# A change to a kernel

A Trainium2 kernel in Tile for eight cores. Each change is traced through the code before it is run; then its result is given, and at the end why.

## The inputs

From the reference program:

~~~python
kernel_name = 'mk_decoder_preln_d1_seqx_r8_758483'
~~~

The reference program's inputs, by name, type and shape, before any split over the cores:

~~~text
x: bfloat16 [16, 56, 128]
ctx_768: bfloat16 [16, 1500, 96]
L0_attn_W_qkv: bfloat16 [128, 384]
L0_attn_b_qkv: bfloat16 [384]
L0_attn_W_out: bfloat16 [128, 128]
L0_attn_b_out: bfloat16 [128]
L0_xattn_Wq: bfloat16 [128, 1024]
L0_xattn_Wkv: bfloat16 [96, 2048]
L0_xattn_Wproj: bfloat16 [1024, 128]
L0_xattn_bproj: bfloat16 [128]
L0_ffn_gate_w: bfloat16 [8, 128]
L0_ffn_ln_gamma: bfloat16 [128]
L0_ffn_ln_beta: bfloat16 [128]
L0_ffn_fc1s: bfloat16 [8, 512, 128]
L0_ffn_b1s: bfloat16 [8, 512]
L0_ffn_fc2s: bfloat16 [8, 128, 512]
L0_ffn_b2s: bfloat16 [8, 128]
~~~

## The kernel

This version passes the check below.

~~~python
import numpy as np
import ml_dtypes
import concourse.bass as bass
from concourse import mybir
F32 = mybir.dt.float32
BF = mybir.dt.bfloat16
FH = mybir.dt.float16
ALU = mybir.AluOpType
ACTF = mybir.ActivationFunctionType
AX = mybir.AxisListType
ENG = mybir.EngineType
EPS = 1e-5
ALL = [list(range(8))]
TIE = 2.0 ** -37
def input_shard_spec():
    m = ("core_a", "core_b", "hbm")
    return {
        "x": (m, None, None),
        "ctx_768": (m, None, None),
        "L0_xattn_Wq": (None, m),
        "L0_xattn_Wproj": (m, None),
        "L0_ffn_fc1s": (m, None, None),
        "L0_ffn_fc2s": (m, None, None),
        "L0_ffn_b1s": (m, None),
    }
def _consts():
    p = np.arange(128)
    c = np.zeros((128, 24), np.float32)
    for j in range(4):
        c[:, j] = ((p // 8) % 4 == j)
    c[:, 4] = p < 127
    c[:, 5] = p == 127
    c[:, 6] = p % 64 < 56
    for e in range(8):
        c[:, 8 + e] = ((p < 24) & (p % 8 == e)) | (p == 56) | (p == 57)
        c[:, 16 + e] = -1.0 * ((p >= 32) & (p < 56) & ((p - 32) % 8 == e))
    t = np.arange(896)
    idx = np.stack([-(t // 128) * 128 * TIE, -(t % 128) * TIE]).astype(ml_dtypes.bfloat16)
    own = np.zeros((8, 2, 128), np.float32)
    for r in range(8):
        i = 112 * r + np.where(p < 64, np.minimum(p, 55), 56 + np.minimum(p - 64, 55))
        own[r, 0], own[r, 1] = (i // 128) * 128 * TIE, (i % 128) * TIE
    own = np.repeat(own[:, :, None, :], 8, axis=2).astype(ml_dtypes.bfloat16)
    eo = np.zeros((128, 2, 56), np.float16)
    for b in range(2):
        for s in range(56):
            eo[64 * b + s, s % 2, 28 * b + s // 2] = 1
    return c, idx, own, eo
def kernel(tc, ins, outs):
    nc = tc.nc
    V, S, G, T, SY = nc.vector, nc.scalar, nc.gpsimd, nc.tensor, nc.sync
    out = outs[0]
    ins = {k: v[tuple(slice(None) for _ in v.shape)] for k, v in ins.items()}
    cnp, inp, onp, enp = _consts()
    ctab = nc.inline_tensor(cnp, name="ctab")
    itab = nc.inline_tensor(inp, name="itab")
    otab = nc.inline_tensor(onp, name="otab")
    etab = nc.inline_tensor(enp.reshape(128, 112), name="etab")
    with tc.sbuf_pool(name="sb", bufs=1) as sb, tc.psum_pool(name="ps", bufs=1) as ps, \
            tc.manual_schedule(engines={ENG.PE, ENG.DVE, ENG.Activation, ENG.SP, ENG.Pool}):
        def t(shape, dt, name, tag=None, bufs=None):
            return sb.tile(shape, dt, name=name, tag=tag or name, bufs=bufs or 1)
        def psS(name, shape=(128, 2, 512), dt=F32):
            return ps.tile(list(shape), dt, name=name, tag="S", bufs=2)
        def psO(i, name, shape=(128, 512), dt=F32):
            return ps.tile(list(shape), dt, name=name, tag=f"O{i}", bufs=1)
        def psM(shape, dt, name):
            return ps.tile(shape, dt, name=name, tag="M", bufs=2)
        def gather(dst, src):
            with tc.collective(replica_groups=ALL, shared_outs=[dst], sems=1) as cc:
                (rv,) = cc.sems
                cc.remote_dma_broadcast_einops(dst, src, remote_sem=rv, repeat="R p f -> S p R f")
                cc.wait_inc(rv, 16, acquire=[dst])
        xs = t([128, 128], BF, "xs")
        xflat = ins["x"].rearrange("b s d -> (b s) d")
        V.memset(xs[96:128, :], 0.0)
        SY.dma_start(xs[0:64, :], xflat[0:64])
        S.dma_start(xs[64:120, :], xflat[56:112])
        cst = t([128, 24], F32, "cst")
        SY.dma_start(cst[:], ctab[:, :])
        wqkv = t([128, 384], BF, "wqkv")
        S.dma_start(wqkv[:], ins["L0_attn_W_qkv"][:, :])
        wq2 = t([128, 128], BF, "wq2")
        SY.dma_start(wq2[:], ins["L0_xattn_Wq"][:, :])
        wp2 = t([128, 128], BF, "wp2")
        SY.dma_start(wp2[:], ins["L0_xattn_Wproj"][:, :])
        S.preload_act_table(ACTF.Exp)
        ident = t([128, 128], BF, "ident")
        V.memset(ident[:], 1.0)
        rows = t([3, 128], BF, "rows")
        rowp = t([1, 256], BF, "rowp")
        G.affine_select(out=ident[:], in_=ident[:], pattern=[[-1, 128]], compare_op=ALU.is_equal, fill=0.0, base=0, channel_multiplier=1)
        G.dma_start(rows[:], ins["L0_attn_b_qkv"].rearrange("(a b) -> a b", a=3))
        y1 = [t([125, 12, 97], BF, f"y{b}") for b in range(2)]
        G.memset(y1[0][:, :, 96:97], 1.0)
        P1 = t([128, 904], BF, "P1")
        G.memset(P1[:, 896:904], 1.0)
        pid = G.partition_id()
        identh = t([128, 128], FH, "identh")
        mhalf = t([128, 1], F32, "mhalf")
        V.memset(mhalf[:], -0.5)
        ones1 = t([1, 128], BF, "ones1")
        V.memset(ones1[:], 1.0)
        v9 = t([128, 16, 9], FH, "v9")
        V.memset(v9[:], 0.0)
        V.memset(v9[0:56, :, 8:9], 1.0)
        V.memset(v9[64:120, :, 8:9], 1.0)
        oT = t([96, 16, 2, 64], FH, "oT")
        V.memset(oT[:, :, :, 56:64], 0.0)
        V.tensor_copy(identh[:], ident[:])
        wout = t([128, 128], BF, "wout")
        ysrc = [ins["ctx_768"][b].rearrange("(p t) c -> p t c", t=12) for b in range(2)]
        SY.dma_start(y1[0][0:112, :, 0:96], ysrc[0][0:112])
        SY.dma_start(y1[0][112:125, :, 0:96], ysrc[0][112:125])
        SY.dma_start(wout[:], ins["L0_attn_W_out"][:, :])
        f1 = t([128, 4, 128], BF, "f1")
        SY.dma_start(f1[:], ins["L0_ffn_fc1s"][0].rearrange("(c p) d -> p c d", p=128))
        f2 = t([128, 512], BF, "f2")
        SY.dma_start(f2[:], ins["L0_ffn_fc2s"][0])
        rows2 = t([2, 128], BF, "rows2")
        SY.dma_start(rows2[0:1, :], ins["L0_ffn_ln_gamma"].unsqueeze(0))
        SY.dma_start(rows2[1:2, :], ins["L0_ffn_ln_beta"].unsqueeze(0))
        g8 = t([8, 128], BF, "g8")
        SY.dma_start(g8[:], ins["L0_ffn_gate_w"][:, :])
        b1r = t([1, 512], BF, "b1r")
        SY.dma_start(b1r[:], ins["L0_ffn_b1s"])
        wk2 = t([96, 128], BF, "wk2")
        wv2 = t([96, 128], BF, "wv2")
        def norm(src, tag):
            st = t([128, 6], F32, tag + "st")
            mv = t([128, 2], F32, tag + "mv")
            ve = t([128, 1], F32, tag + "ve")
            rs = t([128, 1], F32, tag + "rs")
            V.bn_stats(st[:], src)
            V.bn_aggr(mv[:], st[:])
            V.tensor_scalar(ve[:], mv[:, 1:2], EPS, None, op0=ALU.add)
            G.tensor_tensor(rs[:], ve[:], mhalf[:], ALU.pow)
            xn = t([128, 128], FH, tag + "xn")
            V.tensor_scalar(xn[:], src, mv[:, 0:1], rs[:], op0=ALU.subtract, op1=ALU.mult)
            return xn
        xn = norm(xs[:], "l1")
        G.dma_start(wk2[:], ins["L0_xattn_Wkv"][:, bass.ds(pid * 128, 128)])
        G.dma_start(wv2[:], ins["L0_xattn_Wkv"][:, bass.ds(pid * 128 + 1024, 128)])
        G.dma_start(rowp[:, 0:128], ins["L0_attn_b_out"].unsqueeze(0))
        G.dma_start(rowp[:, 128:256], ins["L0_xattn_bproj"].unsqueeze(0))
        pr = psS("pr", (128, 3), BF)
        T.transpose(pr[:], rows[:], ident[0:3, 0:3])
        cols = t([128, 5], F32, "cols")
        S.copy(cols[:, 0:3], pr[:])
        cq = t([128, 1], F32, "cq")
        S.activation(cq[:], cols[:, 0:1], ACTF.Copy, scale=cst[:, 3:4])
        pt = psM([128, 128], FH, "pt1")
        T.transpose(pt[:], xn[:], identh[:])
        xnT = t([128, 128], FH, "xnT")
        V.tensor_copy(xnT[:], pt[:])
        pq_ = psM([128, 128], F32, "pq_")
        T.matmul(pq_[:], lhsT=wqkv[:, 0:128], rhs=xnT[:], start=True, stop=True)
        pk_ = psO(0, "pk_", (128, 128))
        T.matmul(pk_[:], lhsT=wqkv[:, 128:256], rhs=xnT[:], start=True, stop=True)
        pq2 = psO(1, "pq2", (128, 128))
        T.matmul(pq2[:], lhsT=wqkv[:, 0:128], rhs=xnT[:], start=True, stop=True)
        pv = psM([128, 128], F32, "pv")
        T.matmul(pv[:], lhsT=xnT[:], rhs=wqkv[:, 256:384], start=True, stop=True)
        qm = t([128, 3, 128], FH, "qm")
        qm3 = t([128, 128], FH, "qm3")
        kT = t([128, 128], FH, "kT")
        V.scalar_tensor_tensor(out=qm[:], in0=pq_[:].unsqueeze(1).to_broadcast([128, 3, 128]), scalar=cols[:, 0:1],
                               in1=cst[:, 0:3].unsqueeze(2).to_broadcast([128, 3, 128]), op0=ALU.add, op1=ALU.mult)
        S.activation(kT[:], pk_[:], ACTF.Identity, bias=cols[:, 1:2])
        S.activation(qm3[:], pq2[:], ACTF.Identity, scale=cst[:, 3:4], bias=cq[:])
        V.tensor_scalar(v9[:, :, 0:8], pv[:].rearrange("p (h d) -> p h d", d=8), cst[:, 6:7], None, op0=ALU.mult)
        for half in range(2):
            s1 = psS(f"s1{half}")
            for g2 in range(2):
                g = half * 2 + g2
                gr = slice(32 * g, 32 * g + 32)
                for b in range(2):
                    T.matmul(s1[64 * b:64 * b + 64, g2, 0:168].rearrange("p (j q) -> p j q", j=3),
                             lhsT=kT[gr, 64 * b:64 * b + 64], rhs=qm[gr, :, 64 * b:64 * b + 56], start=True, stop=True)
                    T.matmul(s1[64 * b:64 * b + 64, g2, 168:224],
                             lhsT=kT[gr, 64 * b:64 * b + 64], rhs=qm3[gr, 64 * b:64 * b + 56], start=True, stop=True)
            S.activation(P1[:, half * 448:half * 448 + 448].rearrange("p (g c) -> p g c", g=2), s1[:, :, 0:224], ACTF.Exp)
        pw = psM([128, 3, 128], BF, "pw")
        T.transpose(pw[:, 0, :], wq2[:], ident[:])
        T.transpose(pw[:, 1, 0:96], wk2[:], ident[0:96, 0:96])
        T.transpose(pw[:, 2, 0:96], wv2[:], ident[0:96, 0:96])
        wT = t([128, 3, 128], BF, "wT")
        V.tensor_copy(wT[:, 0, :], pw[:, 0, :])
        V.tensor_copy(wT[:, 1:3, 0:96], pw[:, 1:3, 0:96])
        pam = [psO(i, f"pam{i}") for i in range(2)]
        aw = t([128, 2, 96], FH, "aw")
        mw = t([96, 2, 128], FH, "mw")
        for i in range(2):
            r = slice(64 * i, 64 * i + 64)
            T.matmul(pam[i][:, 0:96], lhsT=wT[r, 0, :], rhs=wT[r, 1, 0:96], start=True, stop=True)
        for i in range(2):
            r = slice(64 * i, 64 * i + 64)
            T.matmul(pam[i][0:96, 128:256], lhsT=wT[r, 2, 0:96], rhs=wp2[r, :], start=True, stop=True)
        V.tensor_copy(aw[:, 0, :], pam[0][:, 0:96])
        V.tensor_copy(aw[:, 1, :], pam[1][:, 0:96])
        S.copy(mw[:, 0, :], pam[0][0:96, 128:256])
        S.copy(mw[:, 1, :], pam[1][0:96, 128:256])
        awa = t([128, 8, 192], FH, "awa")
        mwa = t([96, 8, 256], FH, "mwa")
        gather(awa[:], aw[:].rearrange("p a c -> p (a c)"))
        gather(mwa[:], mw[:].rearrange("p a c -> p (a c)"))
        G.memset(y1[1][:, :, 95:97], 1.0)
        SY.dma_start(y1[1][0:112, :, 0:96], ysrc[1][0:112])
        SY.dma_start(y1[1][112:125, :, 0:96], ysrc[1][112:125])
        o1 = psM([128, 16, 9], F32, "o1")
        for h in range(16):
            for b in range(2):
                T.matmul(o1[64 * b:64 * b + 64, h, :], lhsT=P1[64 * b:64 * b + 64, h * 56:h * 56 + 64],
                         rhs=v9[64 * b:64 * b + 64, h, :], start=True, stop=True)
        yT = [t([96, 12, 128], BF, f"yT{b}") for b in range(2)]
        def ytrans(b, eng):
            py = psS(f"py{b}", (96, 2, 8, 128), BF)
            for k in range(12):
                T.transpose(py[:, k // 6, k % 6, 0:125], y1[b][:, k, 0:96], ident[0:125, 0:125])
            (eng.copy if eng is S else eng.tensor_copy)(yT[b][:, :, 0:125].rearrange("p (a k) c -> p a k c", a=2), py[:, :, 0:6, 0:125])
        ytrans(0, S)
        rc1 = t([128, 16], F32, "rc1")
        V.reciprocal(rc1[:], o1[:, :, 8])
        on1 = t([128, 16, 8], FH, "on1")
        V.tensor_tensor(on1[:], o1[:, :, 0:8], rc1[:].unsqueeze(2).to_broadcast([128, 16, 8]), ALU.mult)
        pa = psM([128, 128], FH, "pa")
        T.transpose(pa[:], on1[:].rearrange("p h d -> p (h d)"), identh[:])
        aT = t([128, 128], FH, "aT")
        V.tensor_scalar(aT[:], pa[:], cols[:, 2:3], float(1.0 / np.sqrt(128.0)), op0=ALU.add, op1=ALU.mult)
        po = psM([128, 128], F32, "po")
        T.matmul(po[:], lhsT=ones1[:], rhs=rowp[:, 0:128], start=True, stop=False)
        T.matmul(po[:], lhsT=aT[:], rhs=wout[:], start=False, stop=True)
        x1 = t([128, 128], F32, "x1")
        V.tensor_tensor(x1[:], po[:], xs[:], ALU.add)
        C1 = t([128, 128], FH, "C1")
        G.affine_select(out=C1[:], in_=ident[:], pattern=[[0, 128]], compare_op=ALU.not_equal, fill=-1.0, base=-127, channel_multiplier=1)
        identf = t([128, 128], F32, "identf")
        G.tensor_copy(identf[:], ident[:])
        e127 = t([1, 128], BF, "e127")
        G.memset(e127[:], 0.0)
        G.memset(e127[:, 127:128], 1.0)
        xn2 = norm(x1[:], "l2")
        LW = t([128, 128], FH, "LW")
        fT = t([128, 1024], FH, "fT")
        fraw = t([128, 512], BF, "fraw")
        fw = t([128, 8, 1024], FH, "fw")
        pf = psS("pf", (128, 2, 1024), BF)
        for c in range(4):
            T.transpose(pf[:, 0, 128 * c:128 * c + 128], f1[:, c, :], ident[:])
        for c in range(4):
            T.transpose(pf[:, 1, 128 * c:128 * c + 128], f2[:, 128 * c:128 * c + 128], ident[:])
        S.copy(fraw[:], pf[:, 0, 0:512])
        S.copy(fT[:, 512:1024], pf[:, 1, 0:512])
        pr2 = psO(0, "pr2", (128, 2), BF)
        T.transpose(pr2[:], rows2[:], ident[0:2, 0:2])
        S.copy(cols[:, 3:5], pr2[:])
        gm = t([8, 1], F32, "gm")
        gc = t([8, 128], F32, "gc")
        gT = t([128, 8], F32, "gT")
        pt2 = psM([128, 128], FH, "pt2")
        T.transpose(pt2[:], xn2[:], identh[:])
        xn2T = t([128, 128], FH, "xn2T")
        V.tensor_copy(xn2T[:], pt2[:])
        ytrans(1, S)
        qT = [[t([96, 448], FH, f"qT{b}{i}") for i in range(2)] for b in range(2)]
        for b in range(2):
            for i in range(2):
                pq = psM([96, 448], F32, f"pq{b}{i}") if b == 0 else psO(i, f"pq{b}{i}", (96, 448))
                for k in range(8):
                    h = 8 * i + k
                    T.matmul(pq[:, k * 56:k * 56 + 56], lhsT=awa[:, h // 2, 96 * (h % 2):96 * (h % 2) + 96],
                             rhs=xn2T[:, 64 * b:64 * b + 56], start=True, stop=True)
                if b == 0 and i == 1:
                    S.copy(qT[b][i][:], pq[:])
                else:
                    V.tensor_copy(qT[b][i][:], pq[:])
        V.tensor_scalar(LW[:], C1[:], cols[:, 3:4], None, op0=ALU.mult)
        V.tensor_copy(LW[:, 127:128], cols[:, 4:5])
        b2r = t([1, 1024], BF, "b2r")
        SY.dma_start(b2r[:], ins["L0_ffn_b2s"].rearrange("e d -> (e d)").unsqueeze(0))
        EO = t([128, 112], FH, "EO")
        SY.dma_start(EO[:], etab[:, :])
        spa = t([64, 8, 112], BF, "spa")
        G.memset(spa[0:32], 0.0)
        G.memset(spa[32:64], 1.0)
        SY.dma_start(spa[56:58].rearrange("p r f -> p (r f)"), itab[:, :])
        sel = t([64, 8, 128], BF, "sel")
        G.tensor_copy(sel[:], cst[0:64, 8:16].unsqueeze(2).to_broadcast([64, 8, 128]))
        G.dma_start(sel[58:60].rearrange("p a b -> p (a b)"), otab[bass.ds(pid, 1)].rearrange("r i e f -> (r i) (e f)"))
        EF = t([128, 112], F32, "EF")
        G.tensor_copy(EF[:], EO[:])
        hs = [t([128, 4, 2, 64], FH, f"hs{i}") for i in range(3)]
        for i in range(3):
            G.memset(hs[i][:, :, :, 56:64], 0.0)
        def side(i):
            if i == 3:
                pf3 = psM([128, 512], F32, "pf3")
                T.matmul(pf3[:], lhsT=LW[:], rhs=fraw[:], start=True, stop=False)
                T.matmul(pf3[:], lhsT=e127[:], rhs=b1r[:], start=False, stop=True)
                V.tensor_copy(fT[:, 0:512], pf3[:])
                gather(fw[:], fT[:])
                V.reduce_sum(gm[:], g8[:], axis=AX.X)
                V.tensor_scalar(gm[:], gm[:], 1.0 / 128.0, None, op0=ALU.mult)
                V.tensor_scalar(gc[:], g8[:], gm[:], None, op0=ALU.subtract)
            elif i == 6:
                pgc = psM([128, 8], F32, "pgc")
                T.transpose(pgc[:], gc[:], identf[0:8, 0:8])
                V.tensor_copy(gT[:], pgc[:])
        on = [t([128, 7, 96], FH, f"on{b}") for b in range(2)]
        rc = [[t([128, 4 - i], F32, f"rc{b}{i}") for i in range(2)] for b in range(2)]
        oo = {}
        Ps = {}
        def smm(b, k):
            s2 = psS(f"s2{b}_{k}")
            for i in range(2):
                T.matmul(s2[0:125, i, 0:448], lhsT=yT[b][:, k, 0:125], rhs=qT[b][i][:], start=True, stop=True)
            P = t([125, 896], BF, f"P{b}_{k}", tag="P", bufs=6)
            S.activation(P[:].rearrange("p (a c) -> p a c", a=2), s2[0:125, :, 0:448], ACTF.Exp, scale=0.125)
            Ps[b, k] = P
        def pvmm(b, k):
            if k == 0:
                oo[b] = [psO(i, f"oo{b}{i}") for i in range(2)]
            P = Ps.pop((b, k))
            for j in range(7):
                bank, col = (0, j) if j < 4 else (1, j - 4)
                T.matmul(oo[b][bank][:, col * 97:col * 97 + 97], lhsT=P[:, 128 * j:128 * j + 128], rhs=y1[b][:, k, :],
                         start=(k == 0 and j in (0, 4)), stop=(k == 11), skip_group_check=True)
        def normalize(b):
            for i, lo, n in ((0, 0, 4), (1, 4, 3)):
                o3 = oo[b][i][:, 0:97 * n].rearrange("p (j c) -> p j c", c=97)
                V.reciprocal(rc[b][i][:], o3[:, :, 96])
                V.tensor_tensor(on[b][:, lo:lo + n, :], o3[:, :, 0:96], rc[b][i][:].unsqueeze(2).to_broadcast([128, n, 96]), ALU.mult)
        pend = []
        for i in range(24):
            b, k = divmod(i, 12)
            smm(b, k)
            pend.append((b, k))
            lag = 2 if i < 12 else 4
            while len(pend) > lag:
                pvmm(*pend.pop(0))
                if pend[0] == (1, 0):
                    normalize(0)
            side(i)
        for bk in pend:
            pvmm(*bk)
        S.preload_act_table(ACTF.Gelu_apprx_tanh)
        pot0 = psM([96, 896], FH, "pot0")
        for j in range(7):
            T.transpose(pot0[:, 128 * j:128 * j + 128], on[0][:, j, :], identh[:])
        S.copy(oT[:, :, 0, 0:56], pot0[:].rearrange("p (h s) -> p h s", s=56))
        normalize(1)
        pota = psM([96, 512], FH, "pota")
        for j in range(4):
            T.transpose(pota[:, 128 * j:128 * j + 128], on[1][:, j, :], identh[:])
        V.tensor_copy(oT[:, 0:9, 1, 0:56], pota[:, 0:504].rearrange("p (h s) -> p h s", s=56))
        potb = psS("potb", (96, 512), FH)
        for j in range(3, 7):
            T.transpose(potb[:, 128 * j - 384:128 * j - 256], on[1][:, j, :], identh[:])
        S.copy(oT[:, 9:16, 1, 0:56], potb[:, 120:512].rearrange("p (h s) -> p h s", s=56))
        px = psM([128, 128], F32, "px")
        T.matmul(px[:], lhsT=ones1[:], rhs=rowp[:, 128:256], start=True, stop=False)
        for h in range(16):
            T.matmul(px[:], lhsT=oT[:, h].rearrange("p b s -> p (b s)"), rhs=mwa[:, h // 2, 128 * (h % 2):128 * (h % 2) + 128], start=False, stop=(h == 15))
        x2 = t([128, 128], F32, "x2")
        V.tensor_tensor(x2[:], px[:], x1[:], ALU.add)
        pxt = psM([128, 128], F32, "pxt")
        T.transpose(pxt[:], x2[:], identf[:])
        x2T = t([128, 128], F32, "x2T")
        S.copy(x2T[:], pxt[:])
        st3 = t([128, 6], F32, "st3")
        mv3 = t([128, 2], F32, "mv3")
        V.bn_stats(st3[:], x2[:])
        V.bn_aggr(mv3[:], st3[:])
        ve3 = t([128, 2], F32, "ve3")
        V.tensor_scalar(ve3[:, 0:1], mv3[:, 1:2], EPS, None, op0=ALU.add)
        V.tensor_scalar(ve3[:, 1:2], mv3[:, 1:2], 1.0 + EPS, EPS * EPS, op0=ALU.mult, op1=ALU.add)
        rs3 = t([128, 2], F32, "rs3")
        G.tensor_tensor(rs3[:], ve3[:], mhalf[:].to_broadcast([128, 2]), ALU.pow)
        pg = psM([128, 8], F32, "pg")
        T.matmul(pg[:], lhsT=x2T[:], rhs=gT[:], start=True, stop=True)
        oe = [psO(i, f"oe{i}") for i in range(2)]
        for i in range(2):
            T.matmul(oe[i][:], lhsT=ones1[:], rhs=b2r[:, 512 * i:512 * i + 512], start=True, stop=False, skip_group_check=True)
        v3 = t([128, 3, 8], F32, "v3")
        th = t([128, 8], F32, "th")
        S.activation(th[:], pg[:], ACTF.Tanh, scale=rs3[:, 0:1])
        z = t([128, 128], FH, "z")
        V.tensor_scalar(z[:], x2[:], mv3[:, 0:1], rs3[:, 1:2], op0=ALU.subtract, op1=ALU.mult)
        pz = psM([128, 128], FH, "pz")
        T.transpose(pz[:], z[:], identh[:])
        zT = t([128, 128], FH, "zT")
        S.activation(zT[:], pz[:], ACTF.Identity, scale=cst[:, 4:5], bias=cst[:, 5:6])
        V.tensor_scalar(v3[:, 0, :], th[:], 1.0, 0.5, op0=ALU.add, op1=ALU.mult)
        vb = v3[:].rearrange("p a e -> p (a e)").bitcast(BF).rearrange("p (n two) -> p n two", two=2)[:, :, 1]
        V.tensor_tensor(v3[:, 1, :], v3[:, 0, :], vb[:, 0:8], ALU.subtract)
        V.tensor_tensor(v3[:, 2, :], v3[:, 1, :], vb[:, 8:16], ALU.subtract)
        psp = psM([64, 128], BF, "psp")
        T.transpose(psp[0:24, :], vb, ident[:])
        T.transpose(psp[32:56, :], vb, ident[:])
        spT = t([64, 128], BF, "spT")
        V.tensor_copy(spT[0:24, 0:112].rearrange("p (b s) -> p b s", b=2), psp[0:24, :].rearrange("p (b s) -> p b s", b=2)[:, :, 0:56])
        gather(spa[0:24], spT[0:24, 0:112])
        V.tensor_copy(spT[32:56, :], psp[32:56, :])
        for e in range(8):
            V.tensor_scalar(sel[32:56, e, :], spT[32:56, :], cst[32:56, 16 + e:17 + e], None, op0=ALU.mult)
        u = t([128, 128], F32, "u")
        xu = t([128, 128], F32, "xu")
        V.tensor_scalar(u[:], x2[:], mv3[:, 0:1], rs3[:, 0:1], op0=ALU.subtract, op1=ALU.mult)
        V.tensor_tensor(xu[:], x2[:], u[:], ALU.add)
        Ev = t([128, 8, 112], FH, "Ev")
        for e in range(8):
            G.tensor_scalar(Ev[:, e, :], EO[:], v3[:, 0, e:e + 1], None, op0=ALU.mult)
        oes = [t([128, 4, 128], FH, f"oes{i}") for i in range(2)]
        zv = zT[:].rearrange("p (b s) -> p b s", b=2)[:, :, 0:56]
        def fc1(e):
            ph = psM([128, 448], F32, f"ph{e}")
            for c in range(4):
                T.matmul(ph[:, 112 * c:112 * c + 112].rearrange("p (b s) -> p b s", b=2),
                         lhsT=fw[:, e, 128 * c:128 * c + 128], rhs=zv, start=True, stop=True)
            S.activation(hs[e % 3][:, :, :, 0:56], ph[:].rearrange("p (c b s) -> p c b s", b=2, s=56), ACTF.Gelu_apprx_tanh)
        def fc2(e):
            for c in range(4):
                T.matmul(oe[e // 4][:, (e % 4) * 128:(e % 4) * 128 + 128], lhsT=hs[e % 3][:, c].rearrange("p b s -> p (b s)"),
                         rhs=fw[:, e, 512 + 128 * c:640 + 128 * c], start=False, stop=(c == 3), skip_group_check=True)
        rank = [t([128, 1], F32, f"rank{e}") for e in range(8)]
        dw = [t([128, 112], FH, f"dw{e}") for e in range(8)]
        acts = (4, 6)
        dds = {}
        def dmm(e):
            dds[e] = psS(f"dd{e}")
            for i in range(2):
                T.matmul(dds[e][:, i, 0:448], lhsT=sel[:, e, :], rhs=spa[:, 4 * i:4 * i + 4, :], start=True, stop=True)
        def rk(e):
            dd = dds.pop(e)
            act = e in acts
            jk = t([128, 2, 448], BF, f"jk{e}", tag="jka" if act else "jkv", bufs=1)
            if act:
                S.activation(jk[:], dd[:, :, 0:448], ACTF.Sign, accum_out=rank[e][:])
            else:
                V.tensor_scalar(jk[:], dd[:, :, 0:448], 0.0, None, op0=ALU.is_gt, op1=ALU.add, accum_out=rank[e][:])
        def weigh(e):
            V.scalar_tensor_tensor(out=dw[e][:], in0=rank[e][:].to_broadcast([128, 112]), scalar=-672.0 if e in acts else 111.5,
                                   in1=Ev[:, e, :], op0=ALU.is_lt, op1=ALU.mult)
        for e in range(5):
            fc1(e)
            if e >= 1:
                fc2(e - 1)
        dmm(0)
        rk(0)
        dmm(1)
        rk(1)
        V.tensor_copy(oes[0][:], oe[0][:].rearrange("p (e d) -> p e d", e=4))
        fc1(5)
        fc2(4)
        fc1(6)
        fc2(5)
        dmm(2)
        rk(2)
        fc1(7)
        fc2(6)
        fc2(7)
        S.copy(oes[1][:], oe[1][:].rearrange("p (e d) -> p e d", e=4))
        weigh(0)
        weigh(1)
        dmm(3)
        rk(3)
        dmm(4)
        rk(4)
        res = [psM([56, 128], F32, f"res{i}") for i in range(2)]
        for i in range(2):
            T.matmul(res[i][:], lhsT=EF[:, 56 * i:56 * i + 56], rhs=xu[:], start=True, stop=False, skip_group_check=True)
        def comb(e, stop=False):
            for i in range(2):
                T.matmul(res[i][:], lhsT=dw[e][:, 56 * i:56 * i + 56], rhs=oes[e // 4][:, e % 4, :], start=False, stop=stop, skip_group_check=True)
        comb(0)
        comb(1)
        weigh(2)
        weigh(3)
        dmm(5)
        rk(5)
        dmm(6)
        rk(6)
        comb(2)
        comb(3)
        weigh(4)
        dmm(7)
        rk(7)
        weigh(5)
        weigh(6)
        comb(4)
        comb(5)
        comb(6)
        weigh(7)
        comb(7, True)
        ro = t([56, 256], BF, "ro")
        V.tensor_copy(ro[:, 0:128], res[0][:])
        S.copy(ro[:, 128:256], res[1][:])
        every = t([56, 8, 256], BF, "every")
        gather(every[:], ro[:])
        ov = out.rearrange("(r b) s e -> r (b s e)", r=8).rearrange("r (p f) -> p r f", f=256)
        SY.dma_start(ov, every[:])
~~~

## The check

Each version is built for the chip and then run in the instruction-level simulator with its race detector on. The run must end, and the outputs must be finite and agree with the reference within bounds. A version can fail by a data race, a semaphore race, a deadlock, NaN or inf, wrong values, a read of memory that it has not written, or a refusal by the build. The simulator fills memory that was never written with NaN and refuses most reads of bytes that still belong to an earlier tile. Tile gives a tile its slot at its first write; tiles of one tag take their slots in the order in which the code first writes them, while other ready work may be reordered; a deadlock over slots is found when the kernel is built.

## Change 1, to the kernel above

~~~diff
--- before.py
+++ after.py
@@ -74,6 +74,11 @@
         xs = t([128, 128], BF, "xs")
         xflat = ins["x"].rearrange("b s d -> (b s) d")
         V.memset(xs[96:128, :], 0.0)
+        wz = t([128, 512], BF, "wz")
+        V.memset(wz[:], 0.0)
+        def warm(dst, n, cols=512):
+            for _ in range(n):
+                T.matmul(dst[:, 0:cols], lhsT=wz[:, 0:128], rhs=wz[:, 0:cols], start=True, stop=True)
         SY.dma_start(xs[0:64, :], xflat[0:64])
         S.dma_start(xs[64:120, :], xflat[56:112])
         cst = t([128, 24], F32, "cst")
@@ -126,6 +131,7 @@
         SY.dma_start(b1r[:], ins["L0_ffn_b1s"])
         wk2 = t([96, 128], BF, "wk2")
         wv2 = t([96, 128], BF, "wv2")
+        G.dma_start(wk2[:], ins["L0_xattn_Wkv"][:, bass.ds(pid * 128, 128)])
         def norm(src, tag):
             st = t([128, 6], F32, tag + "st")
             mv = t([128, 2], F32, tag + "mv")
@@ -139,20 +145,23 @@
             V.tensor_scalar(xn[:], src, mv[:, 0:1], rs[:], op0=ALU.subtract, op1=ALU.mult)
             return xn
         xn = norm(xs[:], "l1")
-        G.dma_start(wk2[:], ins["L0_xattn_Wkv"][:, bass.ds(pid * 128, 128)])
         G.dma_start(wv2[:], ins["L0_xattn_Wkv"][:, bass.ds(pid * 128 + 1024, 128)])
         G.dma_start(rowp[:, 0:128], ins["L0_attn_b_out"].unsqueeze(0))
         G.dma_start(rowp[:, 128:256], ins["L0_xattn_bproj"].unsqueeze(0))
+        w0 = psS("w0")[:, 0, :]
+        warm(w0, 5)
         pr = psS("pr", (128, 3), BF)
         T.transpose(pr[:], rows[:], ident[0:3, 0:3])
         cols = t([128, 5], F32, "cols")
         S.copy(cols[:, 0:3], pr[:])
         cq = t([128, 1], F32, "cq")
         S.activation(cq[:], cols[:, 0:1], ACTF.Copy, scale=cst[:, 3:4])
+        warm(w0, 4)
         pt = psM([128, 128], FH, "pt1")
         T.transpose(pt[:], xn[:], identh[:])
         xnT = t([128, 128], FH, "xnT")
         V.tensor_copy(xnT[:], pt[:])
+        warm(w0, 1, 256)
         pq_ = psM([128, 128], F32, "pq_")
         T.matmul(pq_[:], lhsT=wqkv[:, 0:128], rhs=xnT[:], start=True, stop=True)
         pk_ = psO(0, "pk_", (128, 128))
@@ -169,6 +178,7 @@
         S.activation(kT[:], pk_[:], ACTF.Identity, bias=cols[:, 1:2])
         S.activation(qm3[:], pq2[:], ACTF.Identity, scale=cst[:, 3:4], bias=cq[:])
         V.tensor_scalar(v9[:, :, 0:8], pv[:].rearrange("p (h d) -> p h d", d=8), cst[:, 6:7], None, op0=ALU.mult)
+        warm(w0, 3)
         for half in range(2):
             s1 = psS(f"s1{half}")
             for g2 in range(2):
@@ -180,58 +190,53 @@
                     T.matmul(s1[64 * b:64 * b + 64, g2, 168:224],
                              lhsT=kT[gr, 64 * b:64 * b + 64], rhs=qm3[gr, 64 * b:64 * b + 56], start=True, stop=True)
             S.activation(P1[:, half * 448:half * 448 + 448].rearrange("p (g c) -> p g c", g=2), s1[:, :, 0:224], ACTF.Exp)
-        pw = psM([128, 3, 128], BF, "pw")
-        T.transpose(pw[:, 0, :], wq2[:], ident[:])
-        T.transpose(pw[:, 1, 0:96], wk2[:], ident[0:96, 0:96])
-        T.transpose(pw[:, 2, 0:96], wv2[:], ident[0:96, 0:96])
-        wT = t([128, 3, 128], BF, "wT")
-        V.tensor_copy(wT[:, 0, :], pw[:, 0, :])
-        V.tensor_copy(wT[:, 1:3, 0:96], pw[:, 1:3, 0:96])
+        w1 = psO(1, "w1")
+        warm(w1, 3)
+        o1 = psM([128, 16, 9], F32, "o1")
+        for h in range(16):
+            for b in range(2):
+                T.matmul(o1[64 * b:64 * b + 64, h, :], lhsT=P1[64 * b:64 * b + 64, h * 56:h * 56 + 64],
+                         rhs=v9[64 * b:64 * b + 64, h, :], start=True, stop=True)
+        py0 = psS("py0", (96, 2, 8, 128), BF)
+        def y0t(lo, hi):
+            for k in range(lo, hi):
+                T.transpose(py0[:, k // 6, k % 6, 0:125], y1[0][:, k, 0:96], ident[0:125, 0:125])
+        pw = psM([128, 224], BF, "pw")
+        T.transpose(pw[:, 0:128], wq2[:], ident[:])
+        T.transpose(pw[:, 128:224], wk2[:], ident[0:96, 0:96])
+        wT = t([128, 320], BF, "wT")
+        S.copy(wT[:, 0:224], pw[:])
+        y0t(0, 4)
+        rc1 = t([128, 16], F32, "rc1")
+        V.reciprocal(rc1[:], o1[:, :, 8])
+        on1 = t([128, 16, 8], FH, "on1")
+        V.tensor_tensor(on1[:], o1[:, :, 0:8], rc1[:].unsqueeze(2).to_broadcast([128, 16, 8]), ALU.mult)
         pam = [psO(i, f"pam{i}") for i in range(2)]
         aw = t([128, 2, 96], FH, "aw")
         mw = t([96, 2, 128], FH, "mw")
         for i in range(2):
             r = slice(64 * i, 64 * i + 64)
-            T.matmul(pam[i][:, 0:96], lhsT=wT[r, 0, :], rhs=wT[r, 1, 0:96], start=True, stop=True)
-        for i in range(2):
-            r = slice(64 * i, 64 * i + 64)
-            T.matmul(pam[i][0:96, 128:256], lhsT=wT[r, 2, 0:96], rhs=wp2[r, :], start=True, stop=True)
-        V.tensor_copy(aw[:, 0, :], pam[0][:, 0:96])
-        V.tensor_copy(aw[:, 1, :], pam[1][:, 0:96])
-        S.copy(mw[:, 0, :], pam[0][0:96, 128:256])
-        S.copy(mw[:, 1, :], pam[1][0:96, 128:256])
+            T.matmul(pam[i][:, 0:96], lhsT=wT[r, 0:128], rhs=wT[r, 128:224], start=True, stop=True)
+            S.copy(aw[:, i, :], pam[i][:, 0:96])
         awa = t([128, 8, 192], FH, "awa")
         mwa = t([96, 8, 256], FH, "mwa")
         gather(awa[:], aw[:].rearrange("p a c -> p (a c)"))
-        gather(mwa[:], mw[:].rearrange("p a c -> p (a c)"))
         G.memset(y1[1][:, :, 95:97], 1.0)
         SY.dma_start(y1[1][0:112, :, 0:96], ysrc[1][0:112])
         SY.dma_start(y1[1][112:125, :, 0:96], ysrc[1][112:125])
-        o1 = psM([128, 16, 9], F32, "o1")
-        for h in range(16):
-            for b in range(2):
-                T.matmul(o1[64 * b:64 * b + 64, h, :], lhsT=P1[64 * b:64 * b + 64, h * 56:h * 56 + 64],
-                         rhs=v9[64 * b:64 * b + 64, h, :], start=True, stop=True)
-        yT = [t([96, 12, 128], BF, f"yT{b}") for b in range(2)]
-        def ytrans(b, eng):
-            py = psS(f"py{b}", (96, 2, 8, 128), BF)
-            for k in range(12):
-                T.transpose(py[:, k // 6, k % 6, 0:125], y1[b][:, k, 0:96], ident[0:125, 0:125])
-            (eng.copy if eng is S else eng.tensor_copy)(yT[b][:, :, 0:125].rearrange("p (a k) c -> p a k c", a=2), py[:, :, 0:6, 0:125])
-        ytrans(0, S)
-        rc1 = t([128, 16], F32, "rc1")
-        V.reciprocal(rc1[:], o1[:, :, 8])
-        on1 = t([128, 16, 8], FH, "on1")
-        V.tensor_tensor(on1[:], o1[:, :, 0:8], rc1[:].unsqueeze(2).to_broadcast([128, 16, 8]), ALU.mult)
         pa = psM([128, 128], FH, "pa")
         T.transpose(pa[:], on1[:].rearrange("p h d -> p (h d)"), identh[:])
         aT = t([128, 128], FH, "aT")
         V.tensor_scalar(aT[:], pa[:], cols[:, 2:3], float(1.0 / np.sqrt(128.0)), op0=ALU.add, op1=ALU.mult)
+        y0t(4, 8)
         po = psM([128, 128], F32, "po")
         T.matmul(po[:], lhsT=ones1[:], rhs=rowp[:, 0:128], start=True, stop=False)
         T.matmul(po[:], lhsT=aT[:], rhs=wout[:], start=False, stop=True)
         x1 = t([128, 128], F32, "x1")
         V.tensor_tensor(x1[:], po[:], xs[:], ALU.add)
+        y0t(8, 12)
+        yT = [t([96, 12, 128], BF, f"yT{b}") for b in range(2)]
+        S.copy(yT[0][:, :, 0:125].rearrange("p (a k) c -> p a k c", a=2), py0[:, :, 0:6, 0:125])
         C1 = t([128, 128], FH, "C1")
         G.affine_select(out=C1[:], in_=ident[:], pattern=[[0, 128]], compare_op=ALU.not_equal, fill=-1.0, base=-127, channel_multiplier=1)
         identf = t([128, 128], F32, "identf")
@@ -244,13 +249,21 @@
         fT = t([128, 1024], FH, "fT")
         fraw = t([128, 512], BF, "fraw")
         fw = t([128, 8, 1024], FH, "fw")
+        pwv = psM([128, 128], BF, "pwv")
+        T.transpose(pwv[:, 0:96], wv2[:], ident[0:96, 0:96])
+        V.tensor_copy(wT[:, 224:320], pwv[:, 0:96])
         pf = psS("pf", (128, 2, 1024), BF)
         for c in range(4):
             T.transpose(pf[:, 0, 128 * c:128 * c + 128], f1[:, c, :], ident[:])
         for c in range(4):
             T.transpose(pf[:, 1, 128 * c:128 * c + 128], f2[:, 128 * c:128 * c + 128], ident[:])
+        pmm = [psO(i, f"pmm{i}") for i in range(2)]
+        for i in range(2):
+            r = slice(64 * i, 64 * i + 64)
+            T.matmul(pmm[i][0:96, 0:128], lhsT=wT[r, 224:320], rhs=wp2[r, :], start=True, stop=True)
+            S.copy(mw[:, i, :], pmm[i][0:96, 0:128])
+        gather(mwa[:], mw[:].rearrange("p a c -> p (a c)"))
         S.copy(fraw[:], pf[:, 0, 0:512])
-        S.copy(fT[:, 512:1024], pf[:, 1, 0:512])
         pr2 = psO(0, "pr2", (128, 2), BF)
         T.transpose(pr2[:], rows2[:], ident[0:2, 0:2])
         S.copy(cols[:, 3:5], pr2[:])
@@ -261,7 +274,6 @@
         T.transpose(pt2[:], xn2[:], identh[:])
         xn2T = t([128, 128], FH, "xn2T")
         V.tensor_copy(xn2T[:], pt2[:])
-        ytrans(1, S)
         qT = [[t([96, 448], FH, f"qT{b}{i}") for i in range(2)] for b in range(2)]
         for b in range(2):
             for i in range(2):
@@ -274,6 +286,8 @@
                     S.copy(qT[b][i][:], pq[:])
                 else:
                     V.tensor_copy(qT[b][i][:], pq[:])
+            if b == 0:
+                V.tensor_copy(fT[:, 512:1024], pf[:, 1, 0:512])
         V.tensor_scalar(LW[:], C1[:], cols[:, 3:4], None, op0=ALU.mult)
         V.tensor_copy(LW[:, 127:128], cols[:, 4:5])
         b2r = t([1, 1024], BF, "b2r")
@@ -293,7 +307,13 @@
         for i in range(3):
             G.memset(hs[i][:, :, :, 56:64], 0.0)
         def side(i):
-            if i == 3:
+            if i in (4, 6):
+                lo = 0 if i == 4 else 6
+                py = psM([96, 6, 128], BF, f"py1{lo}")
+                for k in range(lo, lo + 6):
+                    T.transpose(py[:, k - lo, 0:125], y1[1][:, k, 0:96], ident[0:125, 0:125])
+                V.tensor_copy(yT[1][:, lo:lo + 6, 0:125], py[:, :, 0:125])
+            elif i == 5:
                 pf3 = psM([128, 512], F32, "pf3")
                 T.matmul(pf3[:], lhsT=LW[:], rhs=fraw[:], start=True, stop=False)
                 T.matmul(pf3[:], lhsT=e127[:], rhs=b1r[:], start=False, stop=True)
@@ -302,7 +322,7 @@
                 V.reduce_sum(gm[:], g8[:], axis=AX.X)
                 V.tensor_scalar(gm[:], gm[:], 1.0 / 128.0, None, op0=ALU.mult)
                 V.tensor_scalar(gc[:], g8[:], gm[:], None, op0=ALU.subtract)
-            elif i == 6:
+            elif i == 8:
                 pgc = psM([128, 8], F32, "pgc")
                 T.transpose(pgc[:], gc[:], identf[0:8, 0:8])
                 V.tensor_copy(gT[:], pgc[:])
@@ -314,12 +334,12 @@
             s2 = psS(f"s2{b}_{k}")
             for i in range(2):
                 T.matmul(s2[0:125, i, 0:448], lhsT=yT[b][:, k, 0:125], rhs=qT[b][i][:], start=True, stop=True)
-            P = t([125, 896], BF, f"P{b}_{k}", tag="P", bufs=6)
+            P = t([125, 896], BF, f"P{b}_{k}", tag="P", bufs=5)
             S.activation(P[:].rearrange("p (a c) -> p a c", a=2), s2[0:125, :, 0:448], ACTF.Exp, scale=0.125)
             Ps[b, k] = P
         def pvmm(b, k):
             if k == 0:
-                oo[b] = [psO(i, f"oo{b}{i}") for i in range(2)]
+                oo[b] = [psO(i, f"oo{b}{i}") if b == 0 else psM([128, 512], F32, f"oo{b}{i}") for i in range(2)]
             P = Ps.pop((b, k))
             for j in range(7):
                 bank, col = (0, j) if j < 4 else (1, j - 4)
@@ -335,7 +355,7 @@
             b, k = divmod(i, 12)
             smm(b, k)
             pend.append((b, k))
-            lag = 2 if i < 12 else 4
+            lag = 2
             while len(pend) > lag:
                 pvmm(*pend.pop(0))
                 if pend[0] == (1, 0):
@@ -344,15 +364,18 @@
         for bk in pend:
             pvmm(*bk)
         S.preload_act_table(ACTF.Gelu_apprx_tanh)
-        pot0 = psM([96, 896], FH, "pot0")
+        pot0 = psO(0, "pot0", (96, 896), FH)
         for j in range(7):
             T.transpose(pot0[:, 128 * j:128 * j + 128], on[0][:, j, :], identh[:])
         S.copy(oT[:, :, 0, 0:56], pot0[:].rearrange("p (h s) -> p h s", s=56))
+        w2 = psS("w2")[:, 0, :]
+        warm(w2, 2)
         normalize(1)
-        pota = psM([96, 512], FH, "pota")
+        pota = psO(1, "pota", (96, 512), FH)
         for j in range(4):
             T.transpose(pota[:, 128 * j:128 * j + 128], on[1][:, j, :], identh[:])
         V.tensor_copy(oT[:, 0:9, 1, 0:56], pota[:, 0:504].rearrange("p (h s) -> p h s", s=56))
+        warm(w2, 1)
         potb = psS("potb", (96, 512), FH)
         for j in range(3, 7):
             T.transpose(potb[:, 128 * j - 384:128 * j - 256], on[1][:, j, :], identh[:])
@@ -376,11 +399,12 @@
         V.tensor_scalar(ve3[:, 1:2], mv3[:, 1:2], 1.0 + EPS, EPS * EPS, op0=ALU.mult, op1=ALU.add)
         rs3 = t([128, 2], F32, "rs3")
         G.tensor_tensor(rs3[:], ve3[:], mhalf[:].to_broadcast([128, 2]), ALU.pow)
-        pg = psM([128, 8], F32, "pg")
+        pg = psS("pg", (128, 8))
         T.matmul(pg[:], lhsT=x2T[:], rhs=gT[:], start=True, stop=True)
         oe = [psO(i, f"oe{i}") for i in range(2)]
         for i in range(2):
             T.matmul(oe[i][:], lhsT=ones1[:], rhs=b2r[:, 512 * i:512 * i + 512], start=True, stop=False, skip_group_check=True)
+        warm(w2, 4)
         v3 = t([128, 3, 8], F32, "v3")
         th = t([128, 8], F32, "th")
         S.activation(th[:], pg[:], ACTF.Tanh, scale=rs3[:, 0:1])
@@ -424,7 +448,7 @@
                          rhs=fw[:, e, 512 + 128 * c:640 + 128 * c], start=False, stop=(c == 3), skip_group_check=True)
         rank = [t([128, 1], F32, f"rank{e}") for e in range(8)]
         dw = [t([128, 112], FH, f"dw{e}") for e in range(8)]
-        acts = (4, 6)
+        acts = (3, 5, 7)
         dds = {}
         def dmm(e):
             dds[e] = psS(f"dd{e}")
@@ -441,55 +465,57 @@
         def weigh(e):
             V.scalar_tensor_tensor(out=dw[e][:], in0=rank[e][:].to_broadcast([128, 112]), scalar=-672.0 if e in acts else 111.5,
                                    in1=Ev[:, e, :], op0=ALU.is_lt, op1=ALU.mult)
-        for e in range(5):
-            fc1(e)
-            if e >= 1:
-                fc2(e - 1)
+        def comb(e, stop=False):
+            for i in range(2):
+                T.matmul(res[i][:], lhsT=dw[e][:, 56 * i:56 * i + 56], rhs=oes[e // 4][:, e % 4, :], start=False, stop=stop, skip_group_check=True)
+        fc1(0)
+        fc1(1)
+        fc2(0)
+        fc1(2)
+        fc2(1)
+        fc1(3)
         dmm(0)
         rk(0)
+        fc2(2)
+        fc1(4)
         dmm(1)
         rk(1)
-        V.tensor_copy(oes[0][:], oe[0][:].rearrange("p (e d) -> p e d", e=4))
+        fc2(3)
+        weigh(0)
         fc1(5)
+        S.copy(oes[0][:], oe[0][:].rearrange("p (e d) -> p e d", e=4))
         fc2(4)
-        fc1(6)
-        fc2(5)
         dmm(2)
         rk(2)
+        fc1(6)
+        weigh(1)
+        fc2(5)
         fc1(7)
         fc2(6)
+        dmm(4)
+        rk(4)
+        weigh(2)
+        dmm(3)
+        rk(3)
         fc2(7)
         S.copy(oes[1][:], oe[1][:].rearrange("p (e d) -> p e d", e=4))
-        weigh(0)
-        weigh(1)
-        dmm(3)
-        rk(3)
-        dmm(4)
-        rk(4)
         res = [psM([56, 128], F32, f"res{i}") for i in range(2)]
         for i in range(2):
             T.matmul(res[i][:], lhsT=EF[:, 56 * i:56 * i + 56], rhs=xu[:], start=True, stop=False, skip_group_check=True)
-        def comb(e, stop=False):
-            for i in range(2):
-                T.matmul(res[i][:], lhsT=dw[e][:, 56 * i:56 * i + 56], rhs=oes[e // 4][:, e % 4, :], start=False, stop=stop, skip_group_check=True)
-        comb(0)
-        comb(1)
-        weigh(2)
-        weigh(3)
+        dmm(6)
+        rk(6)
+        weigh(4)
         dmm(5)
         rk(5)
-        dmm(6)
-        rk(6)
-        comb(2)
-        comb(3)
-        weigh(4)
+        weigh(3)
+        for e in (0, 1, 2, 4, 3):
+            comb(e)
+        weigh(6)
         dmm(7)
         rk(7)
+        comb(6)
         weigh(5)
-        weigh(6)
-        comb(4)
         comb(5)
-        comb(6)
         weigh(7)
         comb(7, True)
         ro = t([56, 256], BF, "ro")
~~~

### Trace

1. Hunks in diff order.
 - `wz` [128,512] BF, V memset, helper `warm`.
 - wk2 DMA moved before `norm`, same Pool queue.
 - `w0` (tag S), warmed four times around pr, pt1, pq_ and s1.
 - `w1` (O1). o1 moved up. py0 (S) split in three. pw and wT reshaped. pam only feeds aw. gather(mwa) moved off.
 - pwv (M), pmm (O0/O1), later gather(mwa); the fT second half is copied by V in the q loop.
 - ytrans(1) becomes two psM pieces in `side(4)` and `side(6)`; pf3 at 5, pgc at 8.
 - P bufs 5, lag 2, oo[1] in tag M, pot0/pota in O0/O1, `w2` (S) warmed at three places, pg in S.
 - acts (3, 5, 7), tail reordered, oes[0] copied by S.

2. PSUM total: S is 2 slots of two banks, O0 and O1 one bank each, M two banks. That makes 8 banks, unchanged. New shapes: py1 6*128*2 = 1536 bytes, pot0 896*2 = 1792, py0 two rows of 8*128*2 = 2048. All fit. SBUF: wz adds 1024 bytes and a P buffer of 1792 goes.

3. Does `warm` read written memory? `V.memset(wz[:], 0.0)` covers all 512 columns; lhsT is 128 columns, rhs 512 or 256, and the output is at most 512 fp32, one bank. `start=True` clears only that bank's bits. By the Trainium skill's PSUM page the cleared region is the 2 KiB bank by the quadrants written, so tiles in other banks keep theirs.

4. Tag S first writes: w0, pr, s10, s11, py0, pf, s2 tiles. Does w0 block anything? Its last write, `warm(w0, 3)`, precedes s10, and pr is released by `S.copy(cols[:, 0:3], pr[:])`. s10 and s11 take those two slots. py0 is first written by y0t(0,4) after both s1 tiles have their Exp; pf takes the remaining slot. s20_0 and s20_1 need py0 (read by the S copy into yT[0]) and pf (read by `S.copy(fraw...)` and the V copy after b == 0). Both readers precede smm(0,0) and depend on nothing in the loop.

5. Tag M: pt1, pq_, pv, o1, pw, pa, po, pwv, pt2, pq00, pq01, py10, pf3, py16, pgc, oo10, oo11, px, then pxt, pz, psp, the ph tiles and the res tiles. o1 needs pq_'s slot, read by qm. pw needs pv's, read by the v9 op, queued on V before rc1. pa waits for o1's reader `on1` or for pw's S copy. pwv follows pa and po. Its V copy sits behind xn2, which needs x1, from po, already earlier on PE. No cycle.

6. O tags. O0: pk_, pam0, pmm0, pr2, pq10, oo00, pot0, oe0. O1: pq2, w1, pam1, pmm1, pq11, oo01, pota, oe1. w1 waits for qm3. pmm0 waits for `S.copy(aw[:, 0, :]...)`; pr2 waits for the mw copy, which S issues before the fraw copy. Each predecessor's reader comes earlier in the code.

7. Weight products. pw[:, 128:224] is the transpose of wk2 [96,128], shape [128,96]; `S.copy(wT[:, 0:224], pw[:])` covers exactly what was written. pam multiplies wT[r,0:128] by wT[r,128:224], K = 64, output 96 columns. pmm uses wT[r,224:320], filled by V from `pwv[:, 0:96]`, output partitions 0:96, matching mw [96,2,128]. The two row tiles write different PSUM tiles, so no bank is shared across row tiles.

8. gather(mwa) moved: could Pool wait on work behind it? mw needs pmm, then the wT copy on V behind xn2, whose `G.tensor_tensor(... ALU.pow)` precedes the gather in the code. The peers' awa sends come earlier still. mwa is first read by the px matmuls, far later. Which queue hosts the wait is not in the printed lines, but no printed dependency runs backward. For spa, the memsets are still ahead of gather(fw) and gather(fw) ahead of gather(spa), as before.

9. Attention loop. yT[1] is filled at i = 4 (k 0..5) and i = 6 (6..11); first read at i = 12. Columns 0:125 are written and read. `gather(fw)` at i = 5 reads fT: half 512:1024 by V earlier, half 0:512 from pf3. gT at 8, used after the loop. Trips: i = 2 pops (0,0); i = 12 pops (0,10); i = 13 pops (0,11), leaves (1,0) first, so normalize(0) runs; i = 14 pops (1,0) and first writes oo10, oo11. At most three P tiles await pvmm against 5 slots. The end pops (1,10), (1,11).

10. oo10 and oo11 take both M slots until normalize(1). Is any M tile first written between? pot0 and pota are O, potb and w2 are S. px comes after normalize(1). pot0's predecessor oo00 was read by normalize(0). Clear.

11. w2 is the doubtful one. S order after s21_11: w2, potb, pg, and `warm(w2, 4)` comes after pg's matmul on PE. w2 thus holds one slot while pg asks for one. If slots rotated strictly, pg would need w2's slot, whose last accessor stands behind pg on PE: a deadlock. But the scheduler hands out slots from a free pool, and potb is released by `S.copy(oT[:, 9:16, 1, 0:56], ...)`, which stands before px. pg therefore gets potb's slot. dd0 and dd1 later take w2's and pg's, the latter freed by the tanh. This closes on free-pool allocation, with some residual doubt.

12. MLP tail. hs rotation: fc1(3) rewrites hs[0] after fc2(0); fc1(4) after fc2(1); fc1(5) after fc2(2); fc1(6) after fc2(3); fc1(7) after fc2(4). Each fc2 reads its own fc1's data. oes[0] is copied after fc2(3), all four experts in oe[0] done; fc2(4) onward writes oe[1]. oes[1] follows fc2(7). S reading oe[0] while PE writes oe[1] is a different bank.

13. Ranking: dd order 0,1,2,4,3,6,5,7, each followed at once by its rk, so two S slots suffice. For Sign, with c greater and one zero, the sum is 2c - 895; c = 111 gives -673, c = 112 gives -671, so -672 is right for any e. weigh(e) follows rk(e) for each e, and comb runs 0,1,2,4,3,6,5,7, once each, after its weigh and its oes copy. res takes M after ph6 and ph7 are read; `comb` is defined before res but first called after it.

14. Banks: pf is read by S in bank 0 and V in bank 1; w0, w1 and w2 are touched by PE alone. New VectorE operations have one PSUM input each, and no new GpSimd operand is in PSUM.

15. No fault was found. The riskiest access is pg's slot beside the live w2, closed by the release of potb through the S copy into `oT[:, 9:16, 1, 0:56]`. The forecast is a pass; if that fails, a slot deadlock at build is the likeliest failure.

Verdict before the run: it passes the check (chance of passing: 77 in 100).

### Result

The version passed the check.

## Why change 1 passed

A near version read memory that it had not written, or went out of bounds:

~~~text
concourse.bass_interp.WorkerFailure: Worker process crashed during simulation: 1 (exit code 1), 2 (exit code 1), 3 (exit code 1), 4 (exit code 1), 5 (exit code 1), 6 (exit code 1), 7 (exit code 1), 8 (exit code 1)
Worker 1 raised RuntimeError: Attempt to read data for psum tensor pw_270 (id: 13) accessed memory that's potentially conflicting with
- pv_200 (line 68, id: 7)
(The other workers' errors are in this exception's `raised`, and on stderr.)
~~~

From that version to this one:

~~~diff
--- before.py
+++ after.py
@@ -202,9 +202,9 @@
             for k in range(lo, hi):
                 T.transpose(py0[:, k // 6, k % 6, 0:125], y1[0][:, k, 0:96], ident[0:125, 0:125])
-        pw = psM([128, 2, 128], BF, "pw")
-        T.transpose(pw[:, 0, :], wq2[:], ident[:])
-        T.transpose(pw[:, 1, 0:96], wk2[:], ident[0:96, 0:96])
-        wT = t([128, 3, 128], BF, "wT")
-        S.copy(wT[:, 0:2, :], pw[:])
+        pw = psM([128, 224], BF, "pw")
+        T.transpose(pw[:, 0:128], wq2[:], ident[:])
+        T.transpose(pw[:, 128:224], wk2[:], ident[0:96, 0:96])
+        wT = t([128, 320], BF, "wT")
+        S.copy(wT[:, 0:224], pw[:])
         y0t(0, 4)
         rc1 = t([128, 16], F32, "rc1")
@@ -217,5 +217,5 @@
         for i in range(2):
             r = slice(64 * i, 64 * i + 64)
-            T.matmul(pam[i][:, 0:96], lhsT=wT[r, 0, :], rhs=wT[r, 1, 0:96], start=True, stop=True)
+            T.matmul(pam[i][:, 0:96], lhsT=wT[r, 0:128], rhs=wT[r, 128:224], start=True, stop=True)
             S.copy(aw[:, i, :], pam[i][:, 0:96])
         awa = t([128, 8, 192], FH, "awa")
@@ -252,5 +252,5 @@
         pwv = psM([128, 128], BF, "pwv")
         T.transpose(pwv[:, 0:96], wv2[:], ident[0:96, 0:96])
-        V.tensor_copy(wT[:, 2, 0:96], pwv[:, 0:96])
+        V.tensor_copy(wT[:, 224:320], pwv[:, 0:96])
         pf = psS("pf", (128, 2, 1024), BF)
         for c in range(4):
@@ -261,5 +261,5 @@
         for i in range(2):
             r = slice(64 * i, 64 * i + 64)
-            T.matmul(pmm[i][0:96, 0:128], lhsT=wT[r, 2, 0:96], rhs=wp2[r, :], start=True, stop=True)
+            T.matmul(pmm[i][0:96, 0:128], lhsT=wT[r, 224:320], rhs=wp2[r, :], start=True, stop=True)
             S.copy(mw[:, i, :], pmm[i][0:96, 0:128])
         gather(mwa[:], mw[:].rearrange("p a c -> p (a c)"))
~~~

The easiest place to break is the S copy out of `pw`. The two transposes fill 128 columns from `wq2` and 96 from `wk2`, which has 96 partitions: 224 in all. Here `pw = psM([128, 224], BF, "pw")` has exactly those columns, so `S.copy(wT[:, 0:224], pw[:])` reads only written bytes.

The near version declared `[128, 2, 128]`, wrote `pw[:, 1, 0:96]` and copied `pw[:]`. That read included `pw[:, 1, 96:128]`: bytes 448 to 511 of a 512-byte row, which no transpose had written. `pv` is [128,128] F32, also 512 bytes, in the same tag M with two slots. The message names `pw_270` against `pv_200`, so `pw` held `pv`'s slot and the tail still belonged to `pv`. The rule comes from the check and the message: most reads of bytes that still belong to an earlier tile are refused, and this copy's read was.

The kernel before the change also left `pw` partly unwritten, but was protected by `V.tensor_copy(wT[:, 1:3, 0:96], pw[:, 1:3, 0:96])`, which skipped the gap. Folding two copies into one lost that slice; packing the columns makes the single copy sound. The near version's matmul took only `wT[r, 1, 0:96]`, so the stale columns would not have reached a result; chip not run.

The trace in hindsight. Step 7 decided it: "covers exactly what was written" recounts to 128 + 96 = 224 and is the line the near version lacked. Step 5 put `pw` in `pv`'s slot, which the near version's message bears out there. Step 15 named `pg` beside the live `w2` as the riskiest access, while the near run failed at `pw`.

Step 14 is false in "New VectorE operations have one PSUM input each": `V.memset(wz[:], 0.0)` has none.

Step 11 rested on free-pool allocation; the pass settles that `pg` finds a slot in this order. Step 8 left the queue of the collective's wait open. By default `cc.wait_inc` executes nothing and holds no engine; this core's later reads and writes of the tile in `acquire=[dst]` wait for the count.

To carry over. When several PSUM-to-SBUF copies are folded into one whole-tile copy, count the columns the transposes wrote against the columns the copy reads, because a gap may still belong to the slot's earlier tile.
